# A change to a kernel

A Trainium2 kernel in Tile for eight cores. Each change is traced through the code before it is run; then its result is given, and at the end why.

## The inputs

From the reference program:

~~~python
kernel_name = 'mk_adaln_ffn_d1_seqx_r4_637a3e'
_drawn_inputs = setup_float32
def setup_float32(seed: int=0):
    np.random.seed(seed)
    _w = jnp.asarray
    def _rec_inputs():
        import jax
        import jax.numpy as jnp
        _rk = jax.random.key(0)
        x = -0.000125 + 0.9999 * jax.random.normal(jax.random.fold_in(_rk, 1), (32, 64, 256), jnp.float32)
        _lenS = 64 - jax.random.randint(jax.random.fold_in(_rk, 7), (32,), 0, max(1, 64 // 4) + 1, jnp.int32)
        _lenS2 = 64 - jax.random.randint(jax.random.fold_in(_rk, 8), (32,), 0, max(1, 64 // 4) + 1, jnp.int32)
        cond_1024 = jax.random.uniform(jax.random.fold_in(_rk, 11), (32, 256), jnp.float32, 0.0, 0.999927)
        return (x, cond_1024)
    x, cond_1024 = _rec_inputs()
    def _L0_cond_setup():
        import jax, jax.numpy as jnp
        import numpy as np
        DT = 0.001
        key = jax.random.key(0)
        k1, k2 = jax.random.split(key)
        inputs = jax.random.normal(k1, (16, 512, 256), dtype=jnp.float32)
        initial_state = jax.random.uniform(k2, (16, 256), dtype=jnp.float32)
        return {'inputs': inputs, 'initial_state': initial_state}
    _L0_cond_all = _L0_cond_setup()
    _L0_cond_in = {k: v for k, v in _L0_cond_all.items() if k in ()}
    del _L0_cond_all
    def _L0_ffn_setup():
        import jax, jax.numpy as jnp
        import numpy as np
        HID, FFN, E, K = (256, 1024, 8, 2)
        CAP_FACTOR = 1.25
        key = jax.random.key(0)
        k1, k2, k3, k4 = jax.random.split(key, 4)
        B, T = (4, 512)
        x = jax.random.normal(k1, (B, T, HID), dtype=jnp.float32)
        router_w = jax.random.normal(k2, (E, HID), dtype=jnp.float32) * 0.02
        w1 = jax.random.normal(k3, (E, HID, FFN), dtype=jnp.float32) * 0.02
        w2 = jax.random.normal(k4, (E, FFN, HID), dtype=jnp.float32) * 0.02
        return {'x': x, 'router_w': router_w, 'w1': w1, 'w2': w2}
    _L0_ffn_all = _L0_ffn_setup()
    _L0_ffn_in = {k: v for k, v in _L0_ffn_all.items() if k in ('router_w', 'w1', 'w2')}
    del _L0_ffn_all
    return {'x': x, 'cond_1024': cond_1024, 'L0_ffn_router_w': _L0_ffn_in['router_w'], 'L0_ffn_w1': _L0_ffn_in['w1'], 'L0_ffn_w2': _L0_ffn_in['w2']}
def setup_float32(seed=0):
    import zlib
    import numpy as np
    out = dict(_drawn_inputs(seed))
    spreads = {}
    factors = {}
    for name, (base, spread) in spreads.items():
        noise = np.random.default_rng([zlib.crc32(name.encode()), seed]).standard_normal(out[name].shape)
        drawn = base * np.exp(spread * noise) if base else spread * noise
        out[name] = jnp.asarray(drawn.astype(out[name].dtype))
    for name, factor in factors.items():
        out[name] = (out[name] * factor).astype(out[name].dtype)
    return out
def setup_inputs():
    return {k: jnp.asarray(v).astype(jnp.bfloat16) for k, v in setup_float32(0).items()}
~~~

## The kernel

This version passes the check below.

~~~python
import numpy as np
import ml_dtypes
import concourse.bass as bass
from concourse import mybir
from concourse.kernels.custom_comms import mesh
BF = mybir.dt.bfloat16
F32 = mybir.dt.float32
I32 = mybir.dt.int32
I8 = mybir.dt.int8
U32 = mybir.dt.uint32
ALU = mybir.AluOpType
ACT = mybir.ActivationFunctionType
AX = mybir.AxisListType
R = 8
J = 16
H = 256
F = 1024
CAP = 640
BIG = 2.0**100
EARLY = 64
OFF = 256
FIX = float(2**24)
RATE = float(np.float32(0.001)) * FIX
G = [list(range(R))]
def input_shard_spec():
    eight = ("core_a", "core_b", "hbm")
    return {
        "x": (eight, None, None),
        "cond_1024": (eight, None),
        "L0_ffn_w1": (eight, None, None),
        "L0_ffn_w2": (eight, None, None),
    }
def _bf(a):
    return np.ascontiguousarray(a.astype(ml_dtypes.bfloat16))
def _tables():
    p = np.arange(128)
    ident = np.eye(128)
    upper = p[:, None] <= p[None, :]
    iota_e = np.tile(np.arange(8), (128, 2))
    iota_j = np.tile(np.arange(1, J + 1) - OFF, (128, 8))
    mine = p[:, None] // J == np.arange(8)[None, :]
    before = p[None, :8] < p[:, None] // J
    token = np.stack([p + 1, p + 129], 1)
    return _bf(np.concatenate([upper - OFF * ident, iota_e, iota_j, mine, before, token], 1))
def kernel(tc, ins, outs):
    nc = tc.nc
    x, cond, rw = ins["x"], ins["cond_1024"], ins["L0_ffn_router_w"]
    w1, w2 = ins["L0_ffn_w1"], ins["L0_ffn_w2"]
    out = outs[0]
    ov = out.rearrange("(s g b) t h -> (b t) s g h", s=R, g=2)
    V, A, P, T, S = nc.vector, nc.scalar, nc.gpsimd, nc.tensor, nc.sync
    tables = _tables()
    t1 = nc.inline_tensor(tables, name="t1")
    with tc.sbuf_pool(name="sb", bufs=1) as sb, tc.psum_pool(name="ps", bufs=8) as ps:
        def bank(shape, dtype, name):
            return ps.tile(shape, dtype, name=name, tag="bank")
        xs = sb.tile([128, 2, H], BF, name="xs")
        c1 = sb.tile([128, tables.shape[1]], BF, name="c1")
        one = sb.tile([128, 128], BF, name="one")
        cr = sb.tile([128, H], BF, name="cr")
        w1s = sb.tile([128, 2, F], BF, name="w1s")
        w2s = sb.tile([128, 8, H], BF, name="w2s")
        cd = sb.tile([128, H], BF, name="cd")
        tri = sb.tile([128, 65], BF, name="tri")
        ind = sb.tile([128, 2, 65], BF, name="ind")
        ident = [sb.tile([128, 128], BF, name=f"ident{i}") for i in range(2)]
        rwts = sb.tile([128, 2, 2, 10], BF, name="rwt")
        rwt = [rwts[:, i] for i in range(2)]
        void = sb.tile([128, 10], BF, name="eight")
        toks = sb.tile([128, 9], F32, name="toks")
        A.preload_act_table(ACT.Gelu)
        V.memset(cd[:], 0.0)
        V.memset(cr[:], 0.0)
        V.memset(one[:], 1.0)
        S.dma_start(out=xs[:], in_=x.rearrange("(g b) t h -> (b t) g h", b=2))
        for b in range(2):
            S.dma_start(out=cd[b * 64 : b * 64 + 4], in_=cond[:, :])
        S.dma_start(out=cr[0:R], in_=rw[:, :])
        S.dma_start(out=c1[:], in_=t1[:])
        third = ((0, 3), (3, 6), (6, 8))
        for a, b in third:
            S.dma_start(out=w1s[:, :, a * 128 : b * 128], in_=w1[0, :, a * 128 : b * 128].rearrange("(k p) f -> p k f", p=128))
        for a, b in third:
            S.dma_start(out=w2s[:, a:b], in_=w2[0, a * 128 : b * 128].rearrange("(k p) h -> p k h", p=128))
        V.memset(tri[:], 1.0)
        V.memset(toks[:], 0.0)
        V.memset(ind[:], 1000.0)
        for i in range(2):
            V.memset(ident[i][:], 1.0 - 2 * i)
            V.memset(rwt[i], (2 * i - 1) * BIG)
        V.memset(void[:, 0:8], 0.0)
        V.memset(void[:, 8:10], BIG / 256)
        def select(t, pattern, base, mult, op):
            P.affine_select(t, t, pattern, op, 0.0, base=base, channel_multiplier=mult)
        half = [slice(b * 64, b * 64 + 64) for b in range(2)]
        for b in range(2):
            select(tri[half[b]], [[1, 65]], -1, -1, ALU.is_ge)
        for b in range(2):
            select(ind[half[b]], [[-2, 2], [0, 65]], -b, 1, ALU.is_equal)
        for i in range(2):
            select(ident[i][:], [[-1, 128]], 0, 1, ALU.is_equal)
        upoff = c1[:, 0:128]
        ones = one[:]
        iota_e = c1[:, 128:144].rearrange("p (k e) -> p k e", k=2)
        iota_j = c1[:, 144:272].rearrange("p (e j) -> p e j", e=8)
        mine = c1[:, 272:280]
        before = c1[:, 280:288]
        token = c1[:, 288:290]
        tokens = sb.tile([128, 256], BF, name="tokens")
        xall = [sb.tile([128, R, H], BF, name=f"xall{g}") for g in range(2)]
        cntr = sb.tile([128, R, 2], BF, name="cntr")
        tokr = sb.tile([128, R, 9], F32, name="tokr")
        info = sb.tile([128, 3], BF, name="info")
        xr = [sb.tile([128, R, J], BF, name=f"xr{k}") for k in range(2)]
        sall = sb.tile([128, R, 256], BF, name="sall")
        pieces = ((0, 1), (1, 1), (2, 1), (3, 2), (5, 2), (7, 1))
        yall = [sb.tile([128, n, H], BF, name=f"yall{s}") for s, n in pieces]
        ysrc = [yall[i][:, s, :] for i, (s0, n) in enumerate(pieces) for s in range(n)]
        o = sb.tile([128, R, 2, H], BF, name="o")
        def expert(xr, early, gates):
            ht = sb.tile([128, 8, 128], BF, name="ht")
            groups = ((0, 2), (2, 2), (4, 2), (6, 1), (7, 1))
            h1 = [bank([128, fs, 128], F32, "h1") for f0, fs in groups]
            def up(i, k):
                f0, fs = groups[i]
                for f in range(fs):
                    fo = (f0 + f) * 128
                    T.matmul(h1[i][:, f, :], lhsT=w1s[:, k, fo : fo + 128], rhs=xr[k][:], start=k == 0 and f == 0, stop=k == 1 and f == fs - 1)
            for i, (f0, fs) in enumerate(groups):
                up(i, 0)
                up(i, 1)
                A.activation(ht[:, f0 : f0 + fs, :], h1[i][:], ACT.Gelu, scale=1000.0)
            early()
            gs = gates()
            ysend = sb.tile([128, H], BF, name="ysend")
            cut = (0, 96, H)
            y = [bank([128, cut[c + 1] - cut[c]], F32, "y") for c in range(2)]
            for f in range(8):
                for c in (1, 0):
                    T.matmul(y[c][:], lhsT=ht[:, f, :], rhs=w2s[:, f, cut[c] : cut[c + 1]], start=f == 0, stop=f == 7)
            A.mul(ysend[:, 0 : cut[1]], y[0][:], gs)
            V.tensor_tensor(out=ysend[:, cut[1] : H], in0=y[1][:], in1=gs.to_broadcast([128, H - cut[1]]), op=ALU.mult)
            return ysend
        def dispatch(stok, d):
            xsend = [sb.tile([128, 8, J], BF, name=f"xsend{k}") for k in range(2)]
            xt = [[bank([128, 4, J], F32, "xt") for h in range(2)] for k in range(2)]
            for g in (1, 0):
                for k in range(2):
                    for h in range(2):
                        T.matmul(xt[k][h][:], lhsT=stok[:, g, k * 128 : (k + 1) * 128], rhs=d[:, g, h * 4 : h * 4 + 4].rearrange("p e j -> p (e j)"), start=g == 1, stop=g == 0)
            for k in range(2):
                A.copy(xsend[k][:, 0:4], xt[k][0][:])
                V.tensor_copy(xsend[k][:, 4:8], xt[k][1][:])
            return xsend
        with tc.manual_schedule(engines={mybir.EngineType.PE, mybir.EngineType.DVE, mybir.EngineType.Activation}):
            with tc.collective(
                replica_groups=G, shared_outs=[xall[0][:], xall[1][:], cntr[:], tokr[:], info[:], xr[0][:], xr[1][:], *(y[:] for y in yall)], sems=3 + len(pieces)
            ) as cc:
                junk = bank([128, 128], F32, "junk")
                def warm(n, columns=128):
                    for _ in range(n):
                        T.matmul(junk[:, 0:columns], lhsT=one[:], rhs=one[:, 0:columns], start=True, stop=True)
                lg = [bank([128, 10], F32, f"lg{g}") for g in range(2)]
                warm(18)
                for g in range(2):
                    T.matmul(lg[g][:], lhsT=one[:], rhs=void[:], start=True, stop=False)
                rx = sb.tile([128, 2, H], BF, name="rx")
                A.activation(rx[:, 1, 128:H], xs[:, 1, 128:H], ACT.Relu)
                for g, w in ((1, 128), (0, H)):
                    V.tensor_scalar(out=rx[:, g, 0:w], in0=xs[:, g, 0:w], scalar1=0.0, scalar2=None, op0=ALU.max)
                cum = [[bank([128, 2, 65], F32, f"cum{g}{b}") for b in range(2)] for g in range(2)]
                for g in (1, 0):
                    for k in range(2):
                        for b in range(2):
                            T.matmul(cum[g][b][:, k], lhsT=rx[half[b], g, k * 128 : (k + 1) * 128], rhs=tri[half[b]], start=k == 0, stop=False)
                    for k in range(2):
                        for b in range(2):
                            T.matmul(cum[g][b][:, k], lhsT=cd[half[b], k * 128 : (k + 1) * 128], rhs=ind[half[b], g], start=False, stop=k == 1)
                warm(0)
                crt = bank([128, 2, 2, R], F32, "crt")
                for k in range(2):
                    for i in range(2):
                        T.matmul(crt[:, i, k, :], lhsT=cr[:, k * 128 : (k + 1) * 128], rhs=ident[i][:, 0:R], start=True, stop=True)
                warm(4)
                sts = [sb.tile([128, 2, 128], BF, name=f"st{g}") for g in range(2)]
                st = sts[0]
                fl = sb.tile([128, 2, 2, 65], BF, name="fl")
                c24 = [sb.tile([128, 2, 2, 65], I32, name=f"c24_{g}") for g in range(2)]
                top = [c[:].bitcast(I8).rearrange("p b k (t q) -> p b k t q", q=4)[:, :, :, :, 3] for c in c24]
                for g in (1, 0):
                    V.tensor_scalar(out=c24[g][:, 1], in0=cum[g][1][:], scalar1=RATE, scalar2=None, op0=ALU.mult)
                    A.mul(c24[g][:, 0], cum[g][0][:], RATE)
                P.tensor_copy(fl[:, 1], top[1][:, 1])
                A.copy(fl[:, 0], top[1][:, 0])
                P.tensor_tensor(
                    out=sts[1][:].rearrange("p k (b t) -> p k b t", b=2), in0=fl[:, :, :, 1:65].rearrange("p b k t -> p k b t"), in1=fl[:, :, :, 0:64].rearrange("p b k t -> p k b t"), op=ALU.subtract
                )
                V.tensor_copy(rwts[:, :, :, 0:8], crt[:])
                fk = sb.tile([128, 65], BF, name="fk")
                A.copy(fk[:], top[0][:, 1, 1])
                for b, ks in ((0, slice(0, 2)), (1, slice(0, 1)), (1, slice(1, 2))):
                    V.tensor_tensor(out=st[:, ks, half[b]], in0=top[0][:, b, ks, 1:65], in1=top[0][:, b, ks, 0:64], op=ALU.subtract)
                cc.remote_dma_broadcast_einops(xall[0][0:EARLY], xs[0:EARLY, 0, :], remote_sem=cc.sems[2], repeat="R p c -> S p R c")
                stok = sb.tile([128, 2, H], BF, name="stok")
                stp = [bank([128, 2, 128], BF, f"stp{g}") for g in range(2)]
                for i in range(2):
                    for k in range(2):
                        for b in (1, 0):
                            T.matmul(lg[1][half[b]], lhsT=fl[:, b, k, 1 - i : 65 - i], rhs=rwt[i][:, k], start=False, stop=i == k == 1)
                for i in range(2):
                    T.matmul(lg[0][half[0]], lhsT=st[:, i, half[0]], rhs=rwt[0][:, i], start=False, stop=i == 1)
                    T.matmul(lg[0][half[1]], lhsT=fk[:, 1 - i : 65 - i], rhs=rwt[i][:, 1], start=False, stop=False)
                T.matmul(lg[0][half[1]], lhsT=st[:, 0, half[1]], rhs=rwt[0][:, 0], start=False, stop=True)
                for g in range(2):
                    for k in range(2):
                        T.transpose(stp[g][:, k, :], sts[g][:, k, :], ident[0][:])
                    warm(1 - g)
                mx = sb.tile([128, 2, 8], F32, name="mx")
                mi = sb.tile([128, 2, 8], U32, name="mi")
                oh = [sb.tile([128, 16], BF, name=f"oh{g}") for g in range(2)]
                oha = [sb.tile([128, 16], BF, name=f"oha{g}") for g in range(2)]
                dm = sb.tile([128, 2, 1], F32, name="dm")
                th = sb.tile([128, 2, 1], F32, name="th")
                gate = sb.tile([128, 2, 2], F32, name="gate")
                og = sb.tile([128, 2, 16], BF, name="og")
                def onehot(out, index):
                    V.tensor_tensor(out=out[:].rearrange("p (k e) -> p k e", k=2), in0=iota_e, in1=index.unsqueeze(2).to_broadcast([128, 2, 8]), op=ALU.is_equal)
                for g in (1, 0):
                    V.max(mx[:, g, :], lg[g][:])
                for g in (1, 0):
                    V.max_index(mi[:, g, :], mx[:, g, :], lg[g][:])
                for g in (1, 0):
                    onehot(oha[g], mi[:, g, 0:2])
                P.tensor_tensor(out=dm[:], in0=mx[:, :, 0:1], in1=mx[:, :, 1:2], op=ALU.subtract)
                for g in range(2):
                    A.copy(stok[:, g], stp[g][:].rearrange("p k h -> p (k h)"))
                A.activation(th[:], dm[:], ACT.Tanh, scale=500.0)
                pos = [bank([128, 8], F32, f"pos{g}") for g in range(2)]
                d = sb.tile([128, 2, 8, J], BF, name="d")
                for g in (1, 0):
                    todo = [(ones, 1, k) for k in range(2) if g == 0] + [(upoff, g, k) for k in range(2)]
                    for i, (m, gg, k) in enumerate(todo):
                        T.matmul(pos[g][:], lhsT=m, rhs=oha[gg][:, k * 8 : k * 8 + 8], start=i == 0, stop=i == len(todo) - 1)
                warm(4)
                for g in (1, 0):
                    V.tensor_tensor(out=d[:, g], in0=iota_j, in1=pos[g][:].unsqueeze(2).to_broadcast([128, 8, J]), op=ALU.is_equal)
                ml = sb.tile([128, 2, 2], U32, name="ml")
                V.tensor_scalar(out=ml[:], in0=mi[:, :, 0:2], scalar1=7, scalar2=None, op0=ALU.bitwise_and)
                for g in range(2):
                    onehot(oh[g], ml[:, g])
                P.tensor_scalar(out=gate[:, :, 0:1], in0=th[:], scalar1=0.5, scalar2=0.5, op0=ALU.mult, op1=ALU.add)
                P.tensor_scalar(out=gate[:, :, 1:2], in0=th[:], scalar1=-0.5, scalar2=0.5, op0=ALU.mult, op1=ALU.add)
                for g in range(2):
                    P.tensor_tensor(
                        out=og[:, g].rearrange("p (k e) -> p k e", k=2), in0=oh[g][:].rearrange("p (k e) -> p k e", k=2), in1=gate[:, g].unsqueeze(2).to_broadcast([128, 2, 8]), op=ALU.mult
                    )
                xsend = dispatch(stok, d)
                for k in range(2):
                    cc.remote_dma_broadcast_einops(xr[k][:], xsend[k][:], remote_sem=cc.sems[(0, 8)[k]], rearrange="R p S j -> S p R j")
                ti = bank([128, 1], F32, "ti")
                for g in range(2):
                    T.matmul(ti[:], lhsT=d[:, g].rearrange("p e j -> p (e j)"), rhs=token[:, g : g + 1], start=g == 0, stop=g == 1)
                pp = bank([128, 2, 16], F32, "pp")
                T.matmul(pp[:, 0, :], lhsT=upoff, rhs=oh[0][:], start=True, stop=True)
                T.matmul(pp[:, 1, :], lhsT=ones, rhs=oh[0][:], start=True, stop=False)
                T.matmul(pp[:, 1, :], lhsT=upoff, rhs=oh[1][:], start=False, stop=True)
                cnt = bank([128, 24], F32, "cnt")
                for g in range(2):
                    T.matmul(cnt[:, 0:16], lhsT=ones, rhs=oh[g][:], start=g == 0, stop=g == 1)
                for i in range(4):
                    T.matmul(cnt[0:1, 16:24], lhsT=ones[:, 0:1], rhs=oha[i // 2][:, i % 2 * 8 : i % 2 * 8 + 8], start=i == 0, stop=i == 3)
                A.copy(toks[:, 0:1], ti[:])
                cnts = sb.tile([128, 16], BF, name="cnts")
                V.tensor_copy(cnts[:].rearrange("p (e k) -> p e k", k=2), cnt[:, 0:16].rearrange("p (k e) -> p e k", k=2))
                V.tensor_scalar(out=toks[0:1, 1:9], in0=cnt[0:1, 16:24], scalar1=float(J), scalar2=None, op0=ALU.is_gt)
                cc.remote_dma_broadcast_einops(cntr[:], cnts[:].rearrange("p (e k) -> p e k", k=2), remote_sem=cc.sems[1], rearrange="R p S k -> S p R k")
                cc.remote_dma_broadcast_einops(tokr[:], toks[:], remote_sem=cc.sems[1], repeat="R p c -> S p R c")
                pk = sb.tile([128, 2, 16], BF, name="pk")
                for g in range(2):
                    V.scalar_tensor_tensor(out=pk[:, g], in0=pp[:, g], scalar=float(OFF), in1=oh[g][:], op0=ALU.add, op1=ALU.mult)
                tk = bank([128, 2, 128], F32, "tk")
                for g in range(2):
                    for i in range(3 + g):
                        T.matmul(tk[:, g], lhsT=ones, rhs=ones if i else upoff, start=i == 0, stop=i == 2 + g)
                A.copy(tokens[:], tk[:].rearrange("p g t -> p (g t)"))
                warm(1)
                inf = bank([128, 3, 8], F32, "inf")
                parts = [[og[:, g, k * 8 : k * 8 + 8] for g in range(2) for k in range(2)]] + [[pk[:, g, k * 8 : k * 8 + 8] for g in range(2)] for k in range(2)]
                for c, part in enumerate(parts):
                    for i, p in enumerate(part):
                        T.matmul(inf[:, c, :], lhsT=d[:, i * 2 // len(part)].rearrange("p e j -> p (e j)"), rhs=p, start=i == 0, stop=i == len(part) - 1)
                infm = sb.tile([128, 3, 8], F32, name="infm")
                V.tensor_tensor(out=infm[:], in0=inf[:], in1=mine.unsqueeze(1).to_broadcast([128, 3, 8]), op=ALU.mult)
                infs = sb.tile([128, 3, 1], BF, name="infs")
                with nc.allow_low_precision("one of the eight terms is not zero"):
                    V.reduce_sum(out=infs[:], in_=infm[:], axis=AX.X)
                cc.remote_dma_broadcast_einops(xall[0][EARLY:128], xs[EARLY:128, 0, :], remote_sem=cc.sems[2], repeat="R p c -> S p R c")
                cc.remote_dma_broadcast_einops(info[:], infs[:].rearrange("p c o -> p (c o)"), remote_sem=cc.sems[2], rearrange="R (S j) c -> S (R j) c", sizes={"j": J})
                cc.remote_dma_broadcast_einops(xall[1][:], xs[:, 1, :], remote_sem=cc.sems[3], repeat="R p c -> S p R c")
                for k in range(2):
                    cc.wait_inc(cc.sems[(0, 8)[k]], 16, acquire=[xr[k][:]])
                cc.wait_inc(cc.sems[1], 32, acquire=[cntr[:], tokr[:]])
                cc.wait_inc(cc.sems[2], 48, acquire=[info[:], xall[0][:]])
                rem = sb.tile([128, 2], F32, name="rem")
                def scatter(r):
                    V.tensor_scalar(out=sall[:, r], in0=tokens[:], scalar1=tokr[:, r, 0:1], scalar2=None, op0=ALU.is_equal)
                def room():
                    offr = sb.tile([128, 2, R], F32, name="offr")
                    off = sb.tile([128, 2, 1], F32, name="off")
                    V.tensor_tensor(out=offr[:], in0=cntr[:].rearrange("p r k -> p k r"), in1=before.unsqueeze(1).to_broadcast([128, 2, R]), op=ALU.mult)
                    V.reduce_sum(out=off[:], in_=offr[:], axis=AX.X)
                    V.tensor_scalar(out=rem[:], in0=off[:].rearrange("p k o -> p (k o)"), scalar1=-1.0, scalar2=float(CAP), op0=ALU.mult, op1=ALU.add)
                    V.tensor_scalar(out=rem[:], in0=rem[:], scalar1=0.0, scalar2=None, op0=ALU.max)
                    scatter(0)
                def gates():
                    fit = sb.tile([128, 2], F32, name="fit")
                    V.tensor_tensor(out=fit[:], in0=info[:, 1:3], in1=rem[:], op=ALU.is_le)
                    gs = sb.tile([128, 1], F32, name="gs")
                    V.scalar_tensor_tensor(out=gs[:], in0=fit[:, 0:1], scalar=fit[:, 1:2], in1=info[:, 0:1], op0=ALU.mult, op1=ALU.mult)
                    scatter(1)
                    return gs[:]
                flag = sb.tile([1, 1], I32, name="flag")
                ysend = expert(xr, room, gates)
                for r in range(2, R):
                    scatter(r)
                for i, (s0, n) in enumerate(pieces):
                    cc.remote_dma_broadcast_einops(
                        yall[i][:], ysend[s0 * J : (s0 + n) * J, :], remote_sem=cc.sems[min(3 + i, 7)], repeat="R (s j) h -> S (R j) s h", sizes={"j": J}
                    )
                cc.wait_inc(cc.sems[3], 32, acquire=[yall[0][:], xall[1][:]])
                for i in (1, 2, 3):
                    cc.wait_inc(cc.sems[3 + i], 16, acquire=[yall[i][:]])
                cc.wait_inc(cc.sems[7], 32, acquire=[yall[4][:], yall[5][:]])
            po = [[bank([128, n, H], F32, "po") for g in range(2)] for s0, n in pieces]
            def residual(i):
                s0, n = pieces[i]
                T.matmul(po[i][0][:], lhsT=ident[0][:], rhs=xall[0][:, s0 : s0 + n], start=True, stop=False)
            for i in range(4):
                residual(i)
            for i, (s0, n) in enumerate(pieces):
                for g in (1, 0):
                    for s in range(s0, s0 + n):
                        T.matmul(po[i][g][:, s - s0], lhsT=sall[:, s, g * 128 : (g + 1) * 128], rhs=ysrc[s], start=g == 1, stop=g == 1 or s == s0 + n - 1)
                if i in (3, 4):
                    residual(i + 1)
                V.tensor_tensor(out=o[:, s0 : s0 + n, 1], in0=po[i][1][:], in1=xall[1][:, s0 : s0 + n], op=ALU.add)
                if i == 4:
                    with nc.allow_low_precision("a sum of up to 64 ones, in an integer"):
                        V.reduce_sum(out=flag[:], in_=tokr[0:1, :, 1:9], axis=AX.XY)
                A.copy(o[:, s0 : s0 + n, 0], po[i][0][:])
                S.dma_start(out=ov[:, s0 : s0 + n], in_=o[:, s0 : s0 + n])
            full = nc.values_load(flag[0:1, 0:1], min_val=0, max_val=64)
        with tc.If(full > 0):
            stall = sb.tile([128, R, 2, 2, 128], BF, name="stall")
            stmine = sb.tile([128, 2, 2, 128], BF, name="stmine")
            for g in range(2):
                V.tensor_copy(stmine[:, g], sts[g][:])
            mesh.tile_mesh_allgather_device(
                tc,
                stall[:].rearrange("p r g k t -> p r (g k t)"),
                stmine[:].rearrange("p g k t -> p (g k t)"),
                "R p f -> S p R f",
                replica_groups=G,
            )
            facts = sb.tile([128, 8, 2, 3], BF, name="facts")
            for g in range(2):
                V.tensor_tensor(out=facts[:, :, g, 0], in0=og[:, g, 0:8], in1=og[:, g, 8:16], op=ALU.add)
                for k in range(2):
                    V.tensor_copy(facts[:, :, g, 1 + k], pk[:, g, k * 8 : k * 8 + 8])
            factr = sb.tile([128, R, 2, 3], BF, name="factr")
            mesh.tile_mesh_alltoall_device(
                tc, factr[:].rearrange("p r g c -> p r (g c)"), facts[:].rearrange("p e g c -> p e (g c)"), replica_groups=G
            )
            run = sb.tile([128, R, 2], F32, name="run")
            V.memset(run[:, 0], float(CAP))
            for r in range(1, R):
                V.tensor_tensor(out=run[:, r], in0=run[:, r - 1], in1=cntr[:, r - 1], op=ALU.subtract)
            V.tensor_scalar(out=run[:], in0=run[:], scalar1=0.0, scalar2=None, op0=ALU.max)
            ga = sb.tile([128, R, 2], F32, name="ga")
            ok = sb.tile([128, R, 2, 2], F32, name="ok")
            V.tensor_tensor(out=ok[:], in0=factr[:, :, :, 1:3], in1=run[:].unsqueeze(2).to_broadcast([128, R, 2, 2]), op=ALU.is_le)
            V.tensor_tensor(out=ga[:], in0=ok[:, :, :, 0], in1=ok[:, :, :, 1], op=ALU.mult)
            V.tensor_tensor(out=ga[:], in0=ga[:], in1=factr[:, :, :, 0], op=ALU.mult)
            part = sb.tile([128, R, 2, H], BF, name="part")
            with tc.For_i(0, R, 2) as r0:
                hq = sb.tile([128, 8, 2, 2, 128], BF, name="hq")
                for f in range(8):
                    hp = bank([128, 2, 2, 128], F32, "hp")
                    for k in range(2):
                        T.matmul(hp[:], lhsT=w1s[:, k, f * 128 : f * 128 + 128], rhs=stall[:, bass.ds(r0, 2), :, k], start=k == 0, stop=k == 1)
                    A.activation(hq[:, f], hp[:], ACT.Gelu, scale=1000.0)
                for r in range(2):
                    for g in range(2):
                        yp = bank([128, H], F32, "yp")
                        for f in range(8):
                            T.matmul(yp[:], lhsT=hq[:, f, r, g], rhs=w2s[:, f], start=f == 0, stop=f == 7)
                        V.tensor_tensor(
                            out=part[:, bass.ds(r0 + r, 1), g], in0=yp[:].unsqueeze(1), in1=ga[:, bass.ds(r0 + r, 1), g : g + 1].to_broadcast([128, 1, H]), op=ALU.mult
                        )
            parts = sb.tile([128, R, 2, H], BF, name="parts")
            mesh.tile_mesh_alltoall_device(
                tc, parts[:].rearrange("p r g h -> p r (g h)"), part[:].rearrange("p r g h -> p r (g h)"), replica_groups=G
            )
            total = sb.tile([128, 2, H], F32, name="total")
            V.reduce_sum(out=total[:], in_=parts[:].rearrange("p r g h -> p g h r"), axis=AX.X)
            osend = sb.tile([128, 2, H], BF, name="osend")
            V.tensor_tensor(out=osend[:], in0=total[:], in1=xs[:], op=ALU.add)
            oall = sb.tile([128, R, 2, H], BF, name="oall")
            mesh.tile_mesh_allgather_device(
                tc, oall[:].rearrange("p r g h -> p r (g h)"), osend[:].rearrange("p g h -> p (g h)"), "R p f -> S p R f", replica_groups=G
            )
            S.dma_start(out=ov, in_=oall[:])
~~~

## The check

Each version is built for the chip and then run in the instruction-level simulator with its race detector on. The run must end, and the outputs must be finite and agree with the reference within bounds. A version can fail by a data race, a semaphore race, a deadlock, NaN or inf, wrong values, a read of memory that it has not written, or a refusal by the build. The simulator fills memory that was never written with NaN and refuses most reads of bytes that still belong to an earlier tile. Tile gives a tile its slot at its first write; tiles of one tag take their slots in the order in which the code first writes them, while other ready work may be reordered; a deadlock over slots is found when the kernel is built.

## Change 1, to the kernel above

~~~diff
--- before.py
+++ after.py
@@ -69,16 +69,15 @@
         void = sb.tile([128, 10], BF, name="eight")
         toks = sb.tile([128, 9], F32, name="toks")
         A.preload_act_table(ACT.Gelu)
-        V.memset(cd[:], 0.0)
         V.memset(cr[:], 0.0)
         V.memset(one[:], 1.0)
         S.dma_start(out=xs[:], in_=x.rearrange("(g b) t h -> (b t) g h", b=2))
-        for b in range(2):
-            S.dma_start(out=cd[b * 64 : b * 64 + 4], in_=cond[:, :])
+        S.dma_start(out=cd[:], in_=cond[:, :].unsqueeze(0).to_broadcast([32, 4, H]))
         S.dma_start(out=cr[0:R], in_=rw[:, :])
-        S.dma_start(out=c1[:], in_=t1[:])
         third = ((0, 3), (3, 6), (6, 8))
         for a, b in third:
+            if a == 3:
+                S.dma_start(out=c1[:], in_=t1[:])
             S.dma_start(out=w1s[:, :, a * 128 : b * 128], in_=w1[0, :, a * 128 : b * 128].rearrange("(k p) f -> p k f", p=128))
         for a, b in third:
             S.dma_start(out=w2s[:, a:b], in_=w2[0, a * 128 : b * 128].rearrange("(k p) h -> p k h", p=128))
~~~

### Trace

1. The hunk, line by line. `V.memset(cd[:], 0.0)` goes. The two four-row loads `cd[b * 64 : b * 64 + 4]` become one load of all of `cd[:]` from `cond[:, :].unsqueeze(0).to_broadcast([32, 4, H])`. The load of `c1` from `t1` moves from before the `w1s` loop into its trip with `a == 3`. Buffers touched: `cd` (128 x 256 bf16) and `c1` (128 x 290 bf16). No PSUM bank, pool tag, explicit semaphore or tile size changes.

2. Shape of the source. `input_shard_spec` splits `cond_1024` of (32, 256) over eight cores, so each core holds (4, 256). `unsqueeze(0)` gives (1, 4, 256), and the broadcast gives (32, 4, 256), with step 0 on the first dim. That is 32 * 4 * 256 = 32768 elements, and `cd[:]` has 128 * 256 = 32768. Row-major order puts source (q, r) in partition 4q + r, so `cd[p] = cond[p % 4]`.

3. Is this legal as a DMA? The destination's dim 0 walks 128 partitions, one row each, so no later dim steps across partitions. The repetition is on the DRAM source, and the Trainium skill's DMA page allows a source to repeat while forbidding that of a destination. The slowest dims are 32 and 128, so k is 16, and the runs are 512 bytes. There is no cast, as both sides are bf16. Descriptors stay far below 65,535 per engine. What remains is the unequal rank: out has two dims, in has three. No printed line shows whether the builder compares shapes or only element counts; the hardware side takes each access pattern separately. This stays as a residual risk for a refusal, not a finding.

4. Are the rows that matter still right? `ind` is set to 1000 and then filtered with pattern `[[-2, 2], [0, 65]]`, base `-b`, multiplier 1, `is_equal`. In half b only local partition p with p - 2g - b = 0 survives. For b=0: p=0 at g=0 and p=2 at g=1. For b=1: p=1 and p=3. The old loads gave `cd[b*64 + p] = cond[p]` for p below 4. The new load gives `cond[(64b + p) % 4]`, and 64 is a multiple of 4, so it is `cond[p]` again. Identical.

5. What do the formerly zero rows now contribute? The only reader is `lhsT=cd[half[b], k * 128 : (k + 1) * 128], rhs=ind[half[b], g]`, contracted over 64 partitions. Rows 4 to 63 of each half now hold condition values between 0 and 1. The matching `ind` rows are 0, as are the three unselected rows of the first four. Finite times zero adds zero, so `cum` keeps its sums.

6. Does losing the memset leave bytes unwritten? Partitions 0 to 127, all 256 columns, come from the one load, so the matmuls read nothing unwritten. The memset also stood in a WAW order with the two old loads; with one writer that order has no remaining purpose. The RAW edge from this DMA to the PE matmuls is tracked by Tile, and its completion semaphore means landed data.

7. The moved `c1` load. `third = ((0, 3), (3, 6), (6, 8))`: trip one has a=0, no load; trip two has a=3, one load of `c1`; trip three has a=6, none. So it runs exactly once, since the second `for a, b in third` is a separate loop for `w2s`. The first readers are `onehot(oha[g], ...)` through `iota_e`, then `upoff` matmuls, `iota_j`, `token`, `mine` and `before`, all traced later. The slices `upoff = c1[:, 0:128]` and the rest are only views.

8. Could the move close a wait cycle? The SP loads of `xs`, `cd`, `cr`, `w1s` and `c1` read inputs or the inline tensor, and write single-buffer tiles with nothing earlier in them. None waits for PE, ACT or DVE compute in the manual schedule, apart from `cr[0:R]` after its memset, which precedes everything. Later arrival of `c1` costs only time.

9. Weighing. Values agree, every byte is written once, and orders are tracked. The riskiest new access is the three-dim broadcast source against the two-dim `cd[:]`; equal counts of 32768 and the zero rows from `select(ind...)` support it. The forecast is a pass, with a builder's shape check as the main alternative.

Verdict before the run: it passes the check (chance of passing: 77 in 100).

### Result

The version passed the check.

## Why change 1 passed

A near version read memory that it had not written, or went out of bounds:

~~~text
concourse.bass_interp.WorkerFailure: Worker process crashed during simulation: 1 (exit code 1), 2 (exit code 1), 3 (exit code 1), 5 (exit code 1), 6 (exit code 1), 7 (exit code 1), 8 (exit code 1)
Worker 1 raised ValueError: cd_106: access pattern [[16384, 2], [1, 1024]] at element offset 0, with 2-byte elements, spans bytes [0, 2048) of each partition, counted from the tensor's first byte there, but the tensor's bytes there are [0, 512). On trn2 a run past the end does not wrap into the next partition: it lands on whatever is allocated after the tensor in the same one. Keep the access inside the tensor, or allocate one tensor that covers the whole range
[cut]
~~~

From that version to this one:

~~~diff
--- before.py
+++ after.py
@@ -70,9 +70,8 @@
         toks = sb.tile([128, 9], F32, name="toks")
         A.preload_act_table(ACT.Gelu)
+        V.memset(cr[:], 0.0)
         V.memset(one[:], 1.0)
-        V.memset(cd[:], 0.0)
-        V.memset(cr[:], 0.0)
         S.dma_start(out=xs[:], in_=x.rearrange("(g b) t h -> (b t) g h", b=2))
-        S.dma_start(out=cd[:].rearrange("(b p) h -> b p h", b=2)[:, 0:4], in_=cond[:, :].unsqueeze(0).to_broadcast([2, 4, H]))
+        S.dma_start(out=cd[:], in_=cond[:, :].unsqueeze(0).to_broadcast([32, 4, H]))
         S.dma_start(out=cr[0:R], in_=rw[:, :])
         third = ((0, 3), (3, 6), (6, 8))
~~~

The likeliest break was the destination of the `cond` load. `S.dma_start(out=cd[:], in_=cond[:, :].unsqueeze(0).to_broadcast([32, 4, H]))` writes through plain `cd[:]`, whose dim 0 walks 128 partitions, one row of 256 bf16 (512 bytes) each. The repetition sits only on the DRAM source, and both sides hold 32 * 4 * 256 = 32768 elements.

The near version wrote through `cd[:].rearrange("(b p) h -> b p h", b=2)[:, 0:4]`. There dim 0 has two entries, 64 partitions apart (the message's `[16384, 2]`, 64 * 256), and the four rows become a later run of 1024 elements. The message counts that as bytes [0, 2048) of a partition owning [0, 512). The rule is in the message and the skill's SBUF and DMA pages: partitions come from dim 0 alone.

Filling all rows keeps the values. `select(ind[half[b]], [[-2, 2], [0, 65]], -b, 1, ALU.is_equal)` leaves one row, local p = 2g + b, nonzero. Since 64 is a multiple of 4, that row of `cd` still holds `cond[2g + b]`; the other rows are finite and multiply zero. Full coverage also replaces the removed memset. The move of `c1` issues the load once, at a = 3.

On a chip. No chip run of this version is shown, and a pass in the simulator leaves that open.

The trace in hindsight. The forecast was right. Step 3 decided it: the destination's "dim 0 walks 128 partitions, one row each", which is exactly what the near version lacked. Steps 4 and 5 closed the values and step 6 the coverage. The pass settles step 3's open doubt: the builder accepts a three-dim source against a two-dim `cd[:]`. That doubt rested on builder behaviour that no printed line shows. The recount agrees: 32768 elements on each side, 512-byte rows, k = 16 from dims 32 and 128, one `c1` load.

To carry over. When a DMA fills repeated rows of an SBUF tile, check that the destination reaches partitions through dim 0 alone and that the repeat is on the source; then check that rows once zeroed meet zeros in the other matmul operand.
